# A change to a kernel

A Trainium2 kernel in raw Bass. Each change is traced through the code before it is run; then its result is given, and at the end why.

## The inputs

From the reference program:

~~~python
kernel_name = 'mk_adj_ffn_d2_adj_r2_067f51'
~~~

The reference program's inputs, by name, type and shape:

~~~text
x: float32 [2048, 256]
adj: float32 [2048, 2048]
L0_gnn_W_sa: float32 [256, 256]
L0_gnn_a_sa: float32 [1, 512]
L0_gnn_W_gcnb: float32 [256, 256]
L0_gnn_b_gcnb: float32 [256]
L0_gnn_Wa: float32 [1, 512]
L0_gnn_ba: float32 [1]
L0_gnn_Wb: float32 [1, 512]
L0_gnn_bb: float32 [1]
L0_ffn_gate_w: float32 [256, 8]
L0_ffn_gate_b: float32 [8]
L0_ffn_w1: float32 [8, 256, 1024]
L0_ffn_b1: float32 [8, 1024]
L0_ffn_w2: float32 [8, 1024, 256]
L0_ffn_b2: float32 [8, 256]
L1_gnn_W: float32 [4, 64, 64]
L1_gnn_V: float32 [4, 2, 64, 1]
L1_gnn_enc_bn_gamma: float32 [256]
L1_gnn_enc_bn_beta: float32 [256]
L1_gnn_enc_mlp_W: float32 [256, 256]
L1_gnn_enc_mlp_b: float32 [256]
L1_gnn_enc_mlp_bn_gamma: float32 [256]
L1_gnn_enc_mlp_bn_beta: float32 [256]
L1_gnn_dec_mlp_W: float32 [256, 256]
L1_gnn_dec_mlp_b: float32 [256]
L1_gnn_dec_mlp_bn_gamma: float32 [256]
L1_gnn_dec_mlp_bn_beta: float32 [256]
L1_ffn_Wg: float32 [256, 8]
L1_ffn_bg: float32 [8]
L1_ffn_W1: float32 [8, 256, 1024]
L1_ffn_b1: float32 [8, 1024]
L1_ffn_W2: float32 [8, 1024, 256]
L1_ffn_b2: float32 [8, 256]
~~~

## The kernel

This version passes the check below. Parts that the changes do not touch are left out, as marked.

~~~python
from contextlib import ExitStack
import concourse.bass as bass
from concourse import mybir
F32 = mybir.dt.float32
BF16 = mybir.dt.bfloat16
F32R = mybir.dt.float32r
I32 = mybir.dt.int32
U32 = mybir.dt.uint32
ALU = mybir.AluOpType
ACT = mybir.ActivationFunctionType
AX_X = mybir.AxisListType.X
P = 128
N = 2048
NT = N // P
D = 256
KC = D // P
E = 8
# ... lines 18 to 20 left out
BLK = 256
BT = BLK // P
NB = (TOP * N + E * (BLK - 1)) // BLK
H = 4
DH = D // H
LN_EPS = 1e-5
BN_EPS = 1e-6
ds = bass.ds
VEC_NAMES = ["L1_gnn_enc_bn_gamma", "L1_gnn_enc_bn_beta", "L1_gnn_enc_mlp_b", "L1_gnn_enc_mlp_bn_gamma",
             "L1_gnn_enc_mlp_bn_beta", "L1_gnn_dec_mlp_b", "L1_gnn_dec_mlp_bn_gamma", "L1_gnn_dec_mlp_bn_beta"]
VEC_COL = {name: 8 + KC * i for i, name in enumerate(VEC_NAMES)}
# ... lines 32 to 36 left out
        self.eng, self.sem, self.count = eng, sem, 0
    def did(self, ins):
        ins.then_inc(self.sem, 1)
        self.count += 1
    def settle(self):
        self.eng.wait_ge(self.sem, self.count)
    def link(self, ins):
        self.did(ins)
        self.settle()
# ... lines 46 to 50 left out
def layer_norm_vector(k, dve, chain, var_ready, std_ready, tile_ready, x_ready=None):
# ... lines 52 to 85 left out
def phase_load(k, I):
    nc = k.nc
    RING = 4
    with ExitStack() as ctx:
# ... lines 90 to 94 left out
        ps_adj = ctx.enter_context(nc.psum_tensor("ps_adj", [P, 4, 512], F32))
# ... lines 96 to 102 left out
        dve_done, var_ready, std_ready = k.sem("dve_done_a"), k.sem("var_a"), k.sem("std_a")
# ... lines 104 to 106 left out
        rows = [("L0_gnn_Wa", 0, 4), ("L0_gnn_Wb", 4, 4)] + [(n, VEC_COL[n], KC) for n in VEC_NAMES]
# ... lines 108 to 122 left out
            def _(sp):
                for q in range(4):
                    sp.dma_start(k.x[:, 4 * q:4 * q + 4, :], xv[:, 4 * q:4 * q + 4, :]).then_inc(x_in[q], 16)
                def load(i, u, first):
                    if not first:
                        sp.wait_ge(adj_ps, (i - RING + 1) * GR)
                    sp.dma_start(adj_rows[:, u, :], I["adj"][ds(i * P, P), :]).then_inc(adj_in[u], 16)
                for u in range(RING):
                    load(u, u, True)
                with sp.Fori(1, NT // RING) as g:
                    for u in range(RING):
                        load(g * RING + u, u, False)
                sp.wait_ge(b1_sb, 2)
                sp.dma_start(k.b1_dram, b1_cols[:]).then_inc(b1_out, 16)
                sp.wait_ge(b1_out, 16)
# ... lines 138 to 203 left out
            def _(dve):
                chain = Chain(dve, dve_done)
                layer_norm_vector(k, dve, chain, var_ready, std_ready, tile_ready, x_in)
                with dve.Fori(0, NT) as i:
                    for g in (1, 3):
                        dve.wait_ge(adj_ps, i * GR + g + 1)
                        nc.vector.tensor_copy(k.adjT[:, 4 * g:4 * g + 4, ds(i * P, P)],
                                              ps_adj[:, g, :].rearrange("p (j t) -> p j t", j=4)).then_inc(adj_sb_dve, 1)
def rows_of(I, name, count):
    src = I[name]
# ... lines 214 to 216 left out
def phase_gnn0(k, I):
    nc = k.nc
    HALF = NT // 2
    HW_ = HALF * P
    W = D + 2
    RING = 4
    with ExitStack() as ctx:
        def sb(name, shape, dt=F32):
            return ctx.enter_context(nc.sbuf_tensor(name, shape, dt))
# ... lines 226 to 241 left out
        inv = sb("inv", [P, HALF])
        dve_done, act_done = k.sem("dve_done_b"), k.sem("act_done_b")
        vec_ready, proj_ps, proj_sb = k.sem("vec_ready"), k.sem("proj_ps"), k.sem("proj_sb")
        left_ps, left_sb = k.sem("left_ps"), k.sem("left_sb")
        z_ready, leaky_ready, exp_ready = k.sem("z_ready"), k.sem("leaky_ready"), k.sem("exp_ready")
        edge_ready, edge_used = k.sem("edge_ready"), k.sem("edge_used")
# ... lines 248 to 250 left out
        with ExitStack() as pctx, nc.Block() as block:
            ps_h = pctx.enter_context(nc.psum_tensor("ps_h", [P, 2, 512], F32))
            ps_s = pctx.enter_context(nc.psum_tensor("ps_s", [P, 2, 512], F32))
            ps_left = pctx.enter_context(nc.psum_tensor("ps_left", [P, 4, 512], F32))
# ... lines 255 to 289 left out
            def _(pe):
                pe.wait_ge(vec_ready, 1)
                for n in range(NT):
                    if n >= 2:
                        pe.wait_ge(proj_sb, n - 1)
                    for c in range(KC):
                        nc.tensor.matmul(ps_h[:, n % 2, :], k.xnT[:, c, n * P:(n + 1) * P], k.w_cat[:, c, :],
                                         start=(c == 0), stop=(c == KC - 1))
                    for c in range(KC):
                        ins = nc.tensor.matmul(ps_s[:, n % 2, 0:6], k.xnT[:, c, n * P:(n + 1) * P], vec6[:, c, :],
                                               start=(c == 0), stop=(c == KC - 1))
                    ins.then_inc(proj_ps, 1)
                for q in range(4):
                    for c in range(KC):
                        ins = nc.tensor.matmul(ps_left[:, q, :], left_w[:, c, :], k.xnT[:, c, q * 512:(q + 1) * 512],
                                               start=(c == 0), stop=(c == KC - 1))
                    ins.then_inc(left_ps, 1)
            @block.scalar
            def _(act):
                for q in range(4):
                    act.wait_ge(left_ps, q + 1)
                    nc.scalar.activation(s_left[:, q * 512:(q + 1) * 512], ps_left[:, q, :], ACT.Copy).then_inc(left_sb, 1)
        with ExitStack() as pctx, nc.Block() as block:
            ps = pctx.enter_context(nc.psum_tensor("ps_half", [P, HALF, 512], F32))
            @block.tensor
            def _(pe):
                with pe.Fori(0, 2) as half:
                    for j in range(NT):
                        for i in range(HALF):
                            for part in range(3):
                                ins = nc.tensor.matmul(ps[:, i, 0:W], k.adjT[:, j, ds(half * HW_ + i * P, P)],
# ... lines 321 to 324 left out
                    for j in range(NT):
                        pe.wait_ge(edge_ready, half * NT + j + 1)
                        for i in range(HALF):
                            if j == 0:
                                pe.wait_ge(conv_sb, half * HALF + i + 1)
                            ins = nc.tensor.matmul(ps[:, i, 0:D + 1], ebuf[:, j % RING, i * P:(i + 1) * P], hA[:, j, :],
# ... lines 331 to 334 left out
            def _(act):
                with act.Fori(0, 2) as half:
                    def z_of(j):
# ... lines 338 to 340 left out
                        nc.scalar.activation(zbuf[:, j % 2, :], s_left[:, ds(half * HW_, HW_)], ACT.Identity,
                                             bias=s_right[:, j:j + 1]).then_inc(z_ready, 1)
# ... lines 343 to 413 left out
def block_norm(k, name):
    nc = k.nc
    with ExitStack() as ctx, nc.Block() as block:
        ps_xn = ctx.enter_context(nc.psum_tensor("ps_xn_" + name, [P, 2, 512], F32))
        dve_done, var_ready, std_ready = k.sem("dve_done_" + name), k.sem("var_" + name), k.sem("std_" + name)
        tile_ready, pair_ps, pair_sb = k.sem("tile_" + name), k.sem("pair_ps_" + name), k.sem("pair_sb_" + name)
        @block.vector
        def _(dve):
            layer_norm_vector(k, dve, Chain(dve, dve_done), var_ready, std_ready, tile_ready)
        @block.scalar
        def _(act):
            layer_norm_sqrt(k, act, var_ready, std_ready)
            transpose_xn_scalar(k, act, ps_xn, pair_ps, pair_sb)
        @block.tensor
        def _(pe):
            transpose_xn_tensor(k, pe, ps_xn, tile_ready, pair_ps, pair_sb)
def phase_route(k, layer):
    nc = k.nc
    name = f"r{layer}"
    with ExitStack() as ctx:
        def sb(nm, shape, dt=F32):
            return ctx.enter_context(nc.sbuf_tensor(f"{nm}_{name}", shape, dt))
# ... lines 436 to 450 left out
        ps_l = ctx.enter_context(nc.psum_tensor("ps_l" + name, [P, 512], F32))
# ... lines 452 to 454 left out
        dve_done, slots_ready, scattered = k.sem("dve_done_" + name), k.sem("slots_" + name), k.sem("scattered_" + name)
        flat = lambda t: t.rearrange("p n e -> p (n e)")
        with nc.Block() as block:
            @block.tensor
            def _(pe):
                for n in range(NT):
                    for c in range(KC):
                        ins = nc.tensor.matmul(ps_l[:, n * E:(n + 1) * E], k.xnT[:, c, n * P:(n + 1) * P],
                                               k.gate_w[:, layer, c, :], start=(c == 0), stop=(c == KC - 1))
                ins.then_inc(logit_ps, 1)
                pe.wait_ge(hot_ready, 1)
                nc.tensor.matmul(ps_c[:, 0, 0:NT * E], k.before[:], flat(both[:]), start=True, stop=True)
                nc.tensor.matmul(ps_c[:, 1, 0:NT * E], k.ones[:], flat(both[:]), start=True, stop=True).then_inc(count_ps, 1)
            @block.scalar
            def _(act):
                act.wait_ge(shifted, 1)
                nc.scalar.activation(flat(prob[:]), flat(prob[:]), ACT.Exp).then_inc(exped, 1)
                if layer == 0:
                    act.wait_ge(diff_ready, 1)
                    nc.scalar.activation(k.pair_w[:, :, 1], k.pair_w[:, :, 1], ACT.Exp).then_inc(diff_exp, 1)
# ... lines 475 to 545 left out
            def _(pool):
                pool.wait_ge(slots_ready, 1)
                for n in range(NT):
                    for c in range(TOP):
                        pool.indirect_dma_start(out=k.slots_in, out_offset=bass.IndirectOffsetOnAxis(ap=k.slot[:, c, n:n + 1], axis=0),
                                                in_=k.xn[:, n, :], in_offset=None).then_inc(scattered, 16)
                pool.wait_ge(scattered, 16 * TOP * NT)
# ... lines 553 to 557 left out
def phase_experts(k, layer, w1, w2, b2):
    nc = k.nc
    name = f"x{layer}"
    HC = FT // 2
    PAIRS = FT // 2
    with ExitStack() as ctx:
        def sb(nm, shape, dt=F32):
            return ctx.enter_context(nc.sbuf_tensor(f"{nm}_{name}", shape, dt))
# ... lines 566 to 571 left out
        rows = sb("rows", [P, 2, BT, D])
# ... lines 573 to 576 left out
        ps_t = ctx.enter_context(nc.psum_tensor("ps_t" + name, [P, 512], F32))
        ps_h = ctx.enter_context(nc.psum_tensor("ps_h" + name, [P, FT, BLK], F32))
        ps_y = ctx.enter_context(nc.psum_tensor("ps_y" + name, [P, BT, 512], F32))
# ... lines 580 to 595 left out
        with nc.Block() as block:
            @block.sync
            def _(sp):
                def step(b, u, past, one, two):
# ... lines 600 to 614 left out
                    sp.dma_start(b2_sb[:, u, :], b2[ds(e, 1), :].to_broadcast([P, D])).then_inc(w2_in[u], 16)
                run(step, sp)
            @block.tensor
            def _(pe):
                def turn(b, u, past, one):
                    pe.wait_ge(rows_in[u], 16 * (past + 1))
                    if one:
                        pe.wait_ge(rows_split, b)
                    for c in range(KC):
                        for s in range(BT):
                            ins = nc.tensor.transpose(ps_t[:, c * BLK + s * P:c * BLK + (s + 1) * P],
                                                      rows[:, u, s, c * P:(c + 1) * P], k.ident[:])
                    ins.then_inc(turned, 1)
                def products(b, u, past, one, more):
                    pe.wait_ge(rows_split, b + 1)
                    for m in range(FT):
# ... lines 631 to 634 left out
                        part = slice(m * P, (m + 1) * P)
                        for c in range(KC):
                            ins = split_products(nc, ps_h[:, m, :], (w1_hi[:, c, part], w1_lo[:, c, part]),
                                                 (rows_hi[:, u, c, :], rows_lo[:, u, c, :]), c == 0, c == KC - 1)
                        if m % 2 == 1:
                            ins.then_inc(hid_ps, 1)
                    if more:
                        turn(b + 1, 1 - u, past + u, True)
                    for m in range(FT):
# ... lines 644 to 647 left out
                        for s in range(BT):
                            if one and m == 0:
                                pe.wait_ge(y_sb, (b - 1) * BT + s + 1)
                            part = slice(s * P, (s + 1) * P)
                            ins = split_products(nc, ps_y[:, s, 0:D], (hid_hi[:, m, part], hid_lo[:, m, part]),
                                                 (w2_hi[:, m, :], w2_lo[:, m, :]), m == 0, m == FT - 1)
                        if m % HC == HC - 1:
                            ins.then_inc(y_ps, 1)
# ... lines 656 to 663 left out
            def _(act):
                def high_w1(b, u, past, one):
                    act.wait_ge(w1_in[u], 32 * (past + 1))
                    for h in range(2):
                        if one:
                            act.wait_ge(hid_ps, (b - 1) * PAIRS + 2 * h + 2)
                        chunk = slice(h * HC * P, (h + 1) * HC * P)
                        nc.scalar.activation(w1_hi[:, :, chunk], w1_sb[:, u, :, chunk], ACT.Copy).then_inc(w1_high, 1)
                def high_w2(b, u, past, h, one):
                    act.wait_ge(w2_in[u], 32 * (past + 1))
                    if one:
                        act.wait_ge(y_ps, (b - 1) * 2 + h + 1)
                    chunk = slice(h * HC, (h + 1) * HC)
                    nc.scalar.activation(w2_hi[:, chunk, :], w2_sb[:, u, chunk, :], ACT.Copy).then_inc(w2_high, 1)
# ... lines 678 to 682 left out
                def step(b, u, past, one, two, more=True):
                    for m in range(FT):
# ... lines 685 to 688 left out
                        nc.scalar.activation(hid[:, m, :], ps_h[:, m, :], ACT.Relu, bias=b1_sb[:, u, m:m + 1]).then_inc(hid_full, 1)
# ... lines 690 to 705 left out
            def _(dve):
# ... lines 707 to 711 left out
                def low_w1(b, u, past):
                    for h in range(2):
                        dve.wait_ge(w1_high, b * 2 + h + 1)
                        chunk = slice(h * HC * P, (h + 1) * HC * P)
                        v.tensor_tensor(w1_lo[:, :, chunk], w1_sb[:, u, :, chunk], w1_hi[:, :, chunk].bitcast(F32),
                                        ALU.subtract).then_inc(w1_split, 1)
                def low_w2(b, u, h):
                    dve.wait_ge(w2_high, b * 2 + h + 1)
                    chunk = slice(h * HC, (h + 1) * HC)
                    v.tensor_tensor(w2_lo[:, chunk, :], w2_sb[:, u, chunk, :], w2_hi[:, chunk, :].bitcast(F32),
                                    ALU.subtract).then_inc(w2_split, 1)
                def step(b, u, past, one, two, more=True):
# ... lines 724 to 734 left out
                    if more:
                        low_rows(b + 1, 1 - u)
                        low_w1(b + 1, 1 - u, past + u)
                        low_w2(b + 1, 1 - u, 0)
                    dve.wait_ge(w2_in[u], 32 * (past + 1))
                    dve.wait_ge(y_ps, b * 2 + 2)
                    if two:
                        dve.wait_ge(res_out[u], 16 * past)
                    for s in range(BT):
                        v.tensor_tensor(res[:, u, s, :], ps_y[:, s, 0:D], b2_sb[:, u, :], ALU.add).then_inc(y_sb, 1)
# ... lines 745 to 749 left out
                with dve.Fori(1, NB // 2) as g:
# ... lines 751 to 754 left out
            def _(pool):
                def step(b, u, past, one, two):
                    pool.wait_ge(y_sb, (b + 1) * BT)
                    pool.dma_start(k.slots_out[ds(b * BLK, BLK), :].rearrange("(s p) d -> p s d", p=P), res[:, u]).then_inc(res_out[u], 16)
                run(step, pool)
                pool.wait_ge(res_out[0], 16 * (NB // 2 + 1))
                pool.wait_ge(res_out[1], 16 * (NB // 2))
def phase_combine(k, layer, out=None):
    nc = k.nc
    name = f"c{layer}"
    RING = 4
    with ExitStack() as ctx, nc.Block() as block:
        got = ctx.enter_context(nc.sbuf_tensor("got_" + name, [P, RING, TOP, D], F32))
        fetched = [k.sem(f"fetched{u}_{name}") for u in range(RING)]
        added, stored = k.sem("added_" + name), k.sem("stored_" + name)
        @block.gpsimd
        def _(pool):
            for n in range(NT):
                if n >= RING:
                    pool.wait_ge(added, TOP * (n - RING + 1))
                for c in range(TOP):
                    pool.indirect_dma_start(out=got[:, n % RING, c, :], out_offset=None, in_=k.slots_out,
                                            in_offset=bass.IndirectOffsetOnAxis(ap=k.slot[:, c, n:n + 1], axis=0)).then_inc(fetched[n % RING], 16)
        @block.vector
        def _(dve):
            for n in range(NT):
                dve.wait_ge(fetched[n % RING], 32 * (n // RING + 1))
                for c in range(TOP):
                    if c:
                        dve.wait_ge(added, TOP * n + c)
                    nc.vector.scalar_tensor_tensor(out=k.x[:, n, :], in0=got[:, n % RING, c, :], scalar=k.pair_w[:, n, c:c + 1],
                                                   in1=k.x[:, n, :], op0=ALU.mult, op1=ALU.add).then_inc(added, 1)
        if out is not None:
            ov = out.rearrange("(n p) d -> p n d", p=P)
            @block.sync
            def _(sp):
                for q in range(4):
                    sp.wait_ge(added, TOP * 4 * (q + 1))
                    sp.dma_start(ov[:, 4 * q:4 * q + 4, :], k.x[:, 4 * q:4 * q + 4, :]).then_inc(stored, 16)
                sp.wait_ge(stored, 64)
def phase_gnn1_project(k, I, g):
    nc = k.nc
    with ExitStack() as ctx, nc.Block() as block:
        def sb(name, shape, dt=F32):
            return ctx.enter_context(nc.sbuf_tensor(name, shape, dt))
        head_w = sb("head_w", [P, KC, DH])
        head_v = sb("head_v", [P, KC, 2, DH])
        score_v = sb("score_v", [P, KC, 2])
        junk = sb("junk1", [P, DH])
        f1w = sb("f1w", [P, H, P])
        own_w = sb("own_w", [P, KC, P + 2])
        mlp_rows = sb("mlp_rows", [P, 2, KC, D])
# ... lines 807 to 812 stand in the diff
        g.f1_sb = f1_sb
        WIN = 6
        @block.sync
        def _(sp):
            sp.dma_start(head_w[:], I["L1_gnn_W"].rearrange("(c g) d e -> (g d) c e", g=2)).then_inc(w_in, 16)
            for half in range(2):
                sp.dma_start(head_v[half * DH:(half + 1) * DH].rearrange("p c s e -> p c (s e)"),
# ... lines 820 to 825 stand in the diff
            nc.gpsimd.memset(own_w[:], 0.0).then_inc(zeroed, 1)
            nc.gpsimd.memset(g.near[:, :, DH:2 * DH], 1.0).then_inc(ones_ready, 1)
            pool.wait_ge(ones_ready, 1)
        @block.vector
        def _(dve):
            v = nc.vector
            chain = Chain(dve, dve_done)
            dve.wait_ge(w_in, 16 * (WIN - 1))
            dve.wait_ge(zeroed, 2)
            for c in range(KC):
                for s in range(2):
                    chain.link(v.tensor_tensor_reduce(out=junk[:], in0=head_w[:, c, :], in1=head_v[:, c, s, :], scale=1.0, scalar=0.0,
                                                      op0=ALU.mult, op1=ALU.add, accum_out=score_v[:, c, s:s + 1]))
            for c in range(KC):
                for q in range(2):
                    part = slice(q * DH, (q + 1) * DH)
                    chain.did(v.tensor_copy(own_w[part, c, q * DH:(q + 1) * DH], head_w[part, c, :]))
                    chain.did(v.tensor_copy(own_w[part, c, P + q:P + q + 1], score_v[part, c, 1:2]))
                    chain.did(v.tensor_scalar(f1w[part, 2 * c + q, :], k.ones[part, :], score_v[part, c, 0:1], None, ALU.mult))
            chain.settle()
            v.engine_nop().then_inc(w_ready, 1)
            for n in range(NT):
                dve.wait_ge(proj_ps, n + 1)
                pv = ps_p[:, n % 2, 0:KC * (P + 2)].rearrange("p (c w) -> p c w", c=KC)
                v.tensor_copy(k.xn[:, n, :].rearrange("p (c w) -> p c w", c=KC), pv[:, :, 0:P]).then_inc(dve_done, 1)
                v.tensor_scalar(g.f2_half[:, n, :].rearrange("p (c w) -> p c w", c=KC), pv[:, :, P:P + 2], 0.5, None,
                                ALU.mult).then_inc(proj_sb, 1)
        @block.tensor
        def _(pe):
            pe.wait_ge(w_in, 16 * (WIN - 1))
            pe.wait_ge(w_ready, 1)
            for l in range(2):
                if l:
                    pe.wait_ge(turned_sb, l)
                for kc in range(KC):
                    for oc in range(KC):
                        ins = nc.tensor.transpose(ps_w[:, 0, kc * D + oc * P:kc * D + (oc + 1) * P], mlp_rows[:, l, oc, kc * P:(kc + 1) * P], k.ident[:])
                ins.then_inc(turned, 1)
            for c in range(KC):
                ins = nc.tensor.transpose(ps_w[:, 1, c * P:(c + 1) * P], own_w[:, c, 0:P], k.ident[:])
            ins.then_inc(turned, 1)
            for n in range(NT):
                if n >= 2:
                    pe.wait_ge(proj_sb, n - 1)
                for c in range(KC):
                    ins = nc.tensor.matmul(ps_p[:, n % 2, c * (P + 2):(c + 1) * (P + 2)], k.xnT[:, c, n * P:(n + 1) * P], own_w[:, c, :],
                                           start=True, stop=True)
                ins.then_inc(proj_ps, 1)
            for h in range(H):
                for q in range(4):
                    if h:
                        pe.wait_ge(f1_sb, 4 * (h - 1) + q + 1)
                    nc.tensor.matmul(ps_f[:, q, :], f1w[:, h, :], k.xnT[:, h // 2, q * 512:(q + 1) * 512],
                                     start=True, stop=True).then_inc(f1_ps, 1)
        @block.scalar
        def _(act):
            s = nc.scalar
            for l in range(2):
                act.wait_ge(turned, l + 1)
                s.activation(g.mlp_wT[:, l].rearrange("p c n -> p (c n)"), ps_w[:, 0, :], ACT.Copy).then_inc(turned_sb, 1)
            act.wait_ge(turned, 3)
            s.activation(g.head_wT[:].rearrange("p c n -> p (c n)"), ps_w[:, 1, 0:KC * P], ACT.Copy).then_inc(turned_sb, 1)
            for h in range(H):
                for q in range(4):
                    act.wait_ge(f1_ps, 4 * h + q + 1)
# ... lines 891 to 942 stand in the diff
            dve.sem_inc(sum_free, 2)
# ... lines 944 to 956 stand in the diff
            def divide(hp):
                chain.settle()
# ... lines 959 to 973 stand in the diff
                chain.settle()
                for piece in range(N // CH):
                    invert(1, piece)
# ... lines 977 to 984 stand in the diff
        tmp = ctx.enter_context(nc.sbuf_tensor("tmp_" + name, [P, KC], F32))
        scale = ctx.enter_context(nc.sbuf_tensor("scale_" + name, [P, KC], F32))
        shift = ctx.enter_context(nc.sbuf_tensor("shift_" + name, [P, KC], F32))
# ... lines 988 to 1005 stand in the diff
                chain.settle()
                v.tensor_scalar(var[:], mv[:, :, 1], BN_EPS, None, ALU.add).then_inc(var_ready, 1)
                norms[0] += 1
                dve.wait_ge(std_ready, norms[0])
                link(v.reciprocal(scale[:], std[:]))
                rstd_of(chain, v, scale[:], var[:], tmp[:], None)
# ... lines 1012 to 1065 stand in the diff
    with ExitStack() as ctx, nc.Block() as block:
        ps = ctx.enter_context(nc.psum_tensor("ps_back", [P, 4, 512], F32))
        back_ps, back_sb = k.sem("back_ps"), k.sem("back_sb")
        @block.tensor
        def _(pe):
            for n in range(NT):
                if n >= 4:
                    pe.wait_ge(back_sb, n - 3)
                for c in range(KC):
                    ins = nc.tensor.matmul(ps[:, n % 4, c * P:(c + 1) * P], k.xnT[:, c, n * P:(n + 1) * P], g.head_wT[:, c, :],
                                           start=True, stop=True)
                ins.then_inc(back_ps, 1)
        @block.scalar
        def _(act):
            for n in range(NT):
                act.wait_ge(back_ps, n + 1)
                nc.scalar.activation(k.xn[:, n, :], ps[:, n % 4, 0:D], ACT.Copy).then_inc(back_sb, 1)
def phase_residual(k):
    nc = k.nc
    with ExitStack() as ctx, nc.Block() as block:
        ps = ctx.enter_context(nc.psum_tensor("ps_res", [P, 4, 512], F32))
        res_ps, res_sb = k.sem("res_ps"), k.sem("res_sb")
        @block.tensor
        def _(pe):
            for n in range(NT):
                if n >= 4:
                    pe.wait_ge(res_sb, n - 3)
                for c in range(KC):
                    ins = nc.tensor.transpose(ps[:, n % 4, c * P:(c + 1) * P], k.xnT[:, c, n * P:(n + 1) * P], k.ident[:])
                ins.then_inc(res_ps, 1)
        @block.vector
        def _(dve):
            for n in range(NT):
                dve.wait_ge(res_ps, n + 1)
                nc.vector.tensor_tensor(k.x[:, n, :], k.x[:, n, :], ps[:, n % 4, 0:D], ALU.add).then_inc(res_sb, 1)
def gnn1(k, I):
    nc = k.nc
    with ExitStack() as ctx:
        def sb(name, shape, dt=F32):
# ... lines 1105 to 1110 stand in the diff
        g.head_wT = sb("head_wT", [P, KC, P])
        g.near = sb("near", [P, g.RING, 2 * DH])
        phase_gnn1_project(k, I, g)
        g.edge = sb("edge", [P, g.RING, N])
        g.inv = sb("inv1", [P, KC, N])
        phase_attend(k, g, "enc", True)
        phase_mlp(k, g, "enc_mlp", 0, VEC_COL["L1_gnn_enc_bn_gamma"], VEC_COL["L1_gnn_enc_mlp_b"], VEC_COL["L1_gnn_enc_mlp_bn_gamma"])
        phase_back(k, g)
        phase_attend(k, g, "dec", False)
        phase_mlp(k, g, "dec_mlp", 1, None, VEC_COL["L1_gnn_dec_mlp_b"], VEC_COL["L1_gnn_dec_mlp_bn_gamma"])
        phase_residual(k)
def build(nc, I, out, stop=99):
    with ExitStack() as ctx:
        def sb(name, shape, dt=F32):
            return ctx.enter_context(nc.sbuf_tensor(name, shape, dt))
# ... lines 1126 to 1134 left out
        k.sem = new_sem
        k.slots_in = nc.dram_tensor("slots_in", [NB * BLK, D], F32).ap()
        k.slots_out = nc.dram_tensor("slots_out", [NB * BLK, D], F32).ap()
        k.b1_dram = nc.dram_tensor("b1_dram", [P, 2, E * FT], F32).ap()
        k.x = sb("x", [P, NT, D])
        k.xn = sb("xn", [P, NT, D])
        k.xnT = sb("xnT", [P, KC, N])
        k.adjT = sb("adjT", [P, NT, N], BF16)
        k.ident, k.ones, k.before = sb("ident", [P, P]), sb("ones", [P, P]), sb("before", [P, P])
        k.iota_i, k.iota = sb("iota_i", [P, 32], I32), sb("iota", [P, 32])
        k.vec = sb("vec", [P, VEC_ROWS])
# ... lines 1146 to 1149 left out
        k.slot = sb("slot", [P, TOP, NT], I32)
        k.expert = sb("expert", [P, NB], I32)
        with ExitStack() as gctx:
            k.w_cat = gctx.enter_context(nc.sbuf_tensor("w_cat", [P, KC, 2 * D], F32))
            k.a_sa = gctx.enter_context(nc.sbuf_tensor("a_sa", [P, 2 * D], F32))
            k.b_gcnb = gctx.enter_context(nc.sbuf_tensor("b_gcnb", [P, D], F32))
            k.type_bias = gctx.enter_context(nc.sbuf_tensor("type_bias", [P, 2], F32))
# ... lines 1157 to 1180 left out
def kernel(**inputs):
# ... lines 1182 to 1186 left out
    for name in INPUTS:
        a = np.ascontiguousarray(inputs[name])
        arrays[f"in_{name}"] = a
        aps[name] = nc.dram_tensor(f"in_{name}", a.shape, mybir.dt.from_np(a.dtype), kind="ExternalInput").ap()
    out = nc.dram_tensor("out", (N, D), F32, kind="ExternalOutput").ap()
# ... lines 1192 to 1194 left out
~~~

## The check

Each version is built for the chip and then run in the instruction-level simulator with its race detector on. The run must end, and the outputs must be finite and agree with the reference within bounds. A version can fail by a data race, a semaphore race, a deadlock, NaN or inf, wrong values, a read of memory that it has not written, or a refusal by the build. The simulator fills memory that was never written with NaN and refuses most reads of bytes that still belong to an earlier tile.

## Change 1, to the kernel above

~~~diff
--- before.py
+++ after.py
@@ -807,6 +807,7 @@
         ps_w = ctx.enter_context(nc.psum_tensor("ps_w", [P, 2, 512], F32))
         ps_p = ctx.enter_context(nc.psum_tensor("ps_p", [P, 2, 512], F32))
         ps_f = ctx.enter_context(nc.psum_tensor("ps_f", [P, 4, 512], F32))
+        x_away = k.sem("x_away")
         w_in, zeroed, dve_done, w_ready = k.sem("w_in_p"), k.sem("zeroed_p"), k.sem("dve_done_p"), k.sem("w_ready_p")
         turned, turned_sb, proj_ps, proj_sb = k.sem("turned_p"), k.sem("turned_sb_p"), k.sem("proj_ps_p"), k.sem("proj_sb_p")
         f1_ps, f1_sb, ones_ready = k.sem("f1_ps"), k.sem("f1_sb"), k.sem("ones_ready_p")
@@ -820,6 +821,8 @@
                              I["L1_gnn_V"].rearrange("(c g) s e o -> g c (s e o)", g=2)[half:half + 1].to_broadcast([DH, KC, 2 * DH])).then_inc(w_in, 16)
             sp.dma_start(mlp_rows[:, 0], I["L1_gnn_enc_mlp_W"].rearrange("(c p) n -> p c n", p=P)).then_inc(w_in, 16)
             sp.dma_start(mlp_rows[:, 1], I["L1_gnn_dec_mlp_W"].rearrange("(c p) n -> p c n", p=P)).then_inc(w_in, 16)
+            sp.dma_start(k.x_dram, k.x[:]).then_inc(x_away, 16)
+            sp.wait_ge(x_away, 16)
         @block.gpsimd
         def _(pool):
             nc.gpsimd.memset(f1w[:], 0.0).then_inc(zeroed, 1)
@@ -891,52 +894,90 @@
                     s.activation(g.f1[:, h, q * 512:(q + 1) * 512], ps_f[:, q, :], ACT.Copy).then_inc(f1_sb, 1)
 def phase_attend(k, g, name, first):
     nc = k.nc
+    KEPT = g.KEPT
+    M = len(KEPT)
+    computed = [j for j in range(NT) if first or j not in KEPT]
+    C = len(computed)
+    steps = [(q, j) for q in range(2) for j in range(NT)]
+    def nth(q, j):
+        return q * C + computed.index(j)
+    def nth_kept(q, j):
+        return q * M + KEPT.index(j)
     with ExitStack() as ctx, nc.Block() as block:
         ps = ctx.enter_context(nc.psum_tensor("ps_att_" + name, [P, 2, N], F32))
         tanh_ready, exp_ready, edge_ready, edge_free = (k.sem(s + name) for s in ("tanh_", "exp_", "edge_r_", "edge_f_"))
         near_ready, sum_free, inv_done = k.sem("near_" + name), k.sem("sum_free_" + name), k.sem("inv_" + name)
-        divided = k.sem("divided_" + name)
+        divided, kept_free = k.sem("divided_" + name), k.sem("kept_f_" + name)
+        kept_moved = [k.sem(f"kept_moved{u}_{name}") for u in range(2)]
+        @block.sync
+        def _(sp):
+            with sp.Fori(0, H // 2) as hp:
+                for q in range(2):
+                    for j in KEPT:
+                        m = nth_kept(q, j)
+                        if first:
+                            sp.wait_ge(edge_ready, hp * (2 * NT) + (q * NT + j + 1))
+                            sp.dma_start(k.kept_dram[ds(hp * (2 * M) + m, 1)].rearrange("o p t -> p (o t)"), g.kept[:, m % 2, :]).then_inc(kept_moved[m % 2], 16)
+                        else:
+                            sp.wait_ge(kept_free, hp * (2 * M) + (m + 1))
+                            sp.dma_start(g.kept[:, m % 2, :], k.kept_dram[ds(hp * (2 * M) + m, 1)].rearrange("o p t -> p (o t)")).then_inc(kept_moved[m % 2], 16)
+            for u in range(2):
+                sp.wait_ge(kept_moved[u], 16 * H * M // 2)
         @block.scalar
         def _(act):
             with act.Fori(0, H // 2) as hp:
                 def tanh_of(q, j):
-                    s = hp * (2 * NT) + (q * NT + j)
-                    slot = j % g.RING
+                    c = nth(q, j)
                     act.wait_ge(g.f1_sb, 4 * H)
-                    act.wait_ge(edge_free, s + 1)
-                    nc.scalar.activation(g.edge[:, slot, :], g.f1[:, ds(hp * 2 + q, 1), :].rearrange("p o t -> p (o t)"), ACT.Tanh,
+                    act.wait_ge(edge_free, hp * (2 * C) + (c + 1))
+                    nc.scalar.activation(g.edge[:, c % g.RING, :], g.f1[:, ds(hp * 2 + q, 1), :].rearrange("p o t -> p (o t)"), ACT.Tanh,
                                          scale=0.5, bias=g.f2_half[:, j, ds(hp * 2 + q, 1)]).then_inc(tanh_ready, 1)
                 def exp_of(q, j):
-                    act.wait_ge(tanh_ready, hp * (2 * NT) + (q * NT + j + 1))
-                    nc.scalar.activation(g.edge[:, j % g.RING, :], g.edge[:, j % g.RING, :], ACT.Exp, scale=0.5).then_inc(exp_ready, 1)
-                steps = [(q, j) for q in range(2) for j in range(NT)]
-                tanh_of(0, 0)
-                for i, (q, j) in enumerate(steps):
-                    if i + 1 < len(steps):
-                        tanh_of(*steps[i + 1])
+                    c = nth(q, j)
+                    act.wait_ge(tanh_ready, hp * (2 * C) + (c + 1))
+                    nc.scalar.activation(g.edge[:, c % g.RING, :], g.edge[:, c % g.RING, :], ACT.Exp, scale=0.5).then_inc(exp_ready, 1)
+                mine = [(q, j) for q in range(2) for j in computed]
+                tanh_of(*mine[0])
+                for i, (q, j) in enumerate(mine):
+                    if i + 1 < len(mine):
+                        tanh_of(*mine[i + 1])
                     exp_of(q, j)
         @block.gpsimd
         def _(pool):
             with pool.Fori(0, H // 2) as hp:
-                for q in range(2):
-                    for j in range(NT):
-                        s = hp * (2 * NT) + (q * NT + j)
-                        pool.wait_ge(edge_free, s + 1)
-                        nc.gpsimd.tensor_copy(g.near[:, j % g.RING, 0:DH], k.xn[:, j, ds((hp * 2 + q) * DH, DH)]).then_inc(near_ready, 1)
+                for i, (q, j) in enumerate(steps):
+                    qq, jj = steps[i - g.RING]
+                    wrap = 1 if i < g.RING else 0
+                    if jj in computed:
+                        pool.wait_ge(edge_free, hp * (2 * C) + (nth(qq, jj) - wrap * 2 * C + 1 + g.RING))
+                    else:
+                        pool.wait_ge(kept_free, hp * (2 * M) + (nth_kept(qq, jj) - wrap * 2 * M + 1 + 2))
+                    nc.gpsimd.tensor_copy(g.near[:, j % g.RING, 0:DH], k.xn[:, j, ds((hp * 2 + q) * DH, DH)]).then_inc(near_ready, 1)
         @block.tensor
         def _(pe):
             pe.sem_inc(edge_free, g.RING)
+            pe.sem_inc(kept_free, 2)
             with pe.Fori(0, H // 2) as hp:
-                for q in range(2):
-                    pe.wait_ge(sum_free, hp * 2 + (q + 1))
-                    for j in range(NT):
-                        s = hp * (2 * NT) + (q * NT + j)
-                        pe.wait_ge(near_ready, s + 1)
-                        pe.wait_ge(edge_ready, s + 1)
-                        for i in range(4):
-                            ins = nc.tensor.matmul(ps[:, q, i * 512:(i + 1) * 512], g.near[:, j % g.RING, :],
-                                                   g.edge[:, j % g.RING, i * 512:(i + 1) * 512], start=(j == 0), stop=(j == NT - 1))
-                        ins.then_inc(edge_free, 1)
+                for q, j in steps:
+                    if j == 0:
+                        pe.wait_ge(sum_free, hp * 2 + (q + 1))
+                    pe.wait_ge(near_ready, hp * (2 * NT) + (q * NT + j + 1))
+                    if j in computed:
+                        pe.wait_ge(edge_ready, hp * (2 * C) + (nth(q, j) + 1))
+                    else:
+                        m = nth_kept(q, j)
+                        pe.wait_ge(kept_moved[m % 2], hp * (16 * M) + 16 * (m // 2 + 1))
+                    edge = g.kept[:, nth_kept(q, j) % 2, :] if j in KEPT else g.edge[:, nth(q, j) % g.RING, :]
+                    for i in range(4):
+                        chunk = slice(i * 512, (i + 1) * 512)
+                        if first:
+                            ins = nc.tensor.matmul(ps[:, q, chunk], g.near[:, j % g.RING, :], edge[:, chunk],
+                                                   start=(j == 0), stop=(j == NT - 1))
+                        else:
+                            half = slice(i % 2 * DH, i % 2 * DH + DH)
+                            ins = nc.tensor.matmul(ps[half, q, chunk], g.near[:, j % g.RING, 0:DH], edge[:, chunk],
+                                                   start=(j == 0), stop=(j == NT - 1))
+                    ins.then_inc(edge_free if j in computed else kept_free, 1)
         @block.vector
         def _(dve):
             v = nc.vector
@@ -944,13 +985,17 @@
             chain = Chain(dve, inv_done)
             CH = 256
             def copy_out(hp, q):
-                dve.wait_ge(edge_free, (2 * hp + q + 1) * NT + g.RING)
+                dve.wait_ge(edge_free, (2 * hp + q + 1) * C + g.RING)
                 rows = slice(q * DH, (q + 1) * DH)
                 if first:
                     chain.did(v.tensor_scalar(g.inv[rows, hp, :], ps[DH:2 * DH, q, :], 1e-30, None, ALU.max))
                     v.tensor_copy(k.xnT[rows, hp, :], ps[0:DH, q, :]).then_inc(sum_free, 1)
                 else:
-                    v.tensor_tensor(k.xnT[rows, hp, :], ps[0:DH, q, :], g.inv[rows, hp, :], ALU.mult).then_inc(sum_free, 1)
+                    chunks = lambda t, odd: t.rearrange("p (a b t) -> p a b t", b=2, t=512)[:, :, odd, :]
+                    for odd in range(2):
+                        ins = v.tensor_tensor(chunks(k.xnT[rows, hp, :], odd), chunks(ps[odd * DH:(odd + 1) * DH, q, :], odd),
+                                              chunks(g.inv[rows, hp, :], odd), ALU.mult)
+                    ins.then_inc(sum_free, 1)
             def invert(hp, piece):
                 part = slice(piece * CH, (piece + 1) * CH)
                 chain.did(v.reciprocal(g.inv[:, hp, part], g.inv[:, hp, part]))
@@ -959,15 +1004,25 @@
                 dve.wait_ge(sum_free, 2 * hp + 4)
                 v.tensor_tensor(k.xnT[:, hp, :], k.xnT[:, hp, :], g.inv[:, hp, :], ALU.mult).then_inc(divided, 1)
             for h in range(H):
-                for j in range(NT):
-                    dve.wait_ge(exp_ready, h * NT + j + 1)
-                    v.tensor_tensor(g.edge[:, j % g.RING, :], g.edge[:, j % g.RING, :], k.adjT[:, j, :], ALU.mult).then_inc(edge_ready, 1)
-                    if h and j == 2:
+                for turn, j in enumerate(computed):
+                    n = h * C + turn
+                    dve.wait_ge(exp_ready, n + 1)
+                    slot = g.edge[:, n % g.RING, :]
+                    masked = slot
+                    if j in KEPT:
+                        m = h * M + KEPT.index(j)
+                        masked = g.kept[:, m % 2, :]
+                        if m >= 2:
+                            last = (m - 2) // M * NT + KEPT[(m - 2) % M]
+                            dve.wait_ge(edge_free, last + 1 + g.RING)
+                            dve.wait_ge(kept_moved[m % 2], 16 * (m // 2))
+                    v.tensor_tensor(masked, slot, k.adjT[:, j, :], ALU.mult).then_inc(edge_ready, 1)
+                    if h and turn == 2:
                         copy_out((h - 1) // 2, (h - 1) % 2)
                         chain.settle()
-                    if first and h == 2 and 4 <= j < 4 + N // CH:
-                        invert(0, j - 4)
-                    if first and h == 2 and j == 4 + N // CH:
+                    if first and h == 2 and 4 <= turn < 4 + N // CH:
+                        invert(0, turn - 4)
+                    if first and h == 2 and turn == 4 + N // CH:
                         divide(0)
             copy_out(1, 1)
             if first:
@@ -977,8 +1032,10 @@
                 divide(1)
 def phase_mlp(k, g, name, layer, pre_gamma, bias, gamma):
     nc = k.nc
+    CH = 512
+    pieces = [(q, c) for q in range(N // CH) for c in range(KC)]
     with ExitStack() as ctx, nc.Block() as block:
-        stats = ctx.enter_context(nc.sbuf_tensor("stats_" + name, [P, KC, 4, 6], F32))
+        stats = ctx.enter_context(nc.sbuf_tensor("stats_" + name, [P, KC, N // CH, 6], F32))
         mv = ctx.enter_context(nc.sbuf_tensor("mv_" + name, [P, KC, 2], F32))
         var = ctx.enter_context(nc.sbuf_tensor("var_" + name, [P, KC], F32))
         std = ctx.enter_context(nc.sbuf_tensor("std_" + name, [P, KC], F32))
@@ -988,18 +1045,26 @@
         ps = ctx.enter_context(nc.psum_tensor("ps_mlp_" + name, [P, KC, N], F32))
         dve_done, var_ready, std_ready = k.sem("dve_done_" + name), k.sem("var_" + name), k.sem("std_" + name)
         neg_ready, neg_exp, x_ready, mlp_ps = k.sem("neg_" + name), k.sem("neg_exp_" + name), k.sem("x_ready_" + name), k.sem("mlp_ps_" + name)
+        biased, sum_ready = k.sem("biased_" + name), k.sem("sum_" + name)
         low, high = g.edge[:, 0:KC, :], g.edge[:, KC:2 * KC, :]
         pre_elu = pre_gamma is None
+        past = len(pieces) if pre_elu else 0
+        part = lambda t, q, c: t[:, c, q * CH:(q + 1) * CH]
+        if pre_elu:
+            x_back = k.sem("x_back")
+            @block.sync
+            def _(sp):
+                sp.dma_start(k.x[:], k.x_dram).then_inc(x_back, 16)
+                sp.wait_ge(x_back, 16)
         @block.vector
         def _(dve):
             v = nc.vector
             chain = Chain(dve, dve_done)
             link = chain.link
             norms = [0]
-            def batch_norm(col):
-                for c in range(KC):
-                    for q in range(4):
-                        chain.did(v.bn_stats(stats[:, c, q, :], k.xnT[:, c, q * 512:(q + 1) * 512]))
+            def piece_stats(src, q, c):
+                chain.did(v.bn_stats(stats[:, c, q, :], part(src, q, c)))
+            def scale_and_shift(col):
                 chain.settle()
                 for c in range(KC):
                     chain.did(v.bn_aggr(mv[:, c, :], stats[:, c]))
@@ -1012,54 +1077,88 @@
                 link(v.tensor_tensor(scale[:], scale[:], k.vec[:, col:col + KC], ALU.mult))
                 link(v.tensor_tensor(shift[:], mv[:, :, 0], scale[:], ALU.mult))
                 link(v.tensor_tensor(shift[:], k.vec[:, col + KC:col + 2 * KC], shift[:], ALU.subtract))
-                for c in range(KC):
-                    chain.did(v.tensor_scalar(k.xnT[:, c, :], k.xnT[:, c, :], scale[:, c:c + 1], shift[:, c:c + 1], ALU.mult, ALU.add))
-                chain.settle()
             if pre_elu:
-                for c in range(KC):
-                    v.tensor_scalar(low[:, c, :], k.xnT[:, c, :], 0.0, None, ALU.min).then_inc(neg_ready, 1)
-                for c in range(KC):
-                    link(v.tensor_scalar(k.xnT[:, c, :], k.xnT[:, c, :], 0.0, None, ALU.max))
-                    dve.wait_ge(neg_exp, c + 1)
-                    link(v.scalar_tensor_tensor(out=k.xnT[:, c, :], in0=low[:, c, :], scalar=-1.0, in1=k.xnT[:, c, :], op0=ALU.add, op1=ALU.add))
+                maxed = {}
+                def open_elu(i):
+                    x = part(k.xnT, *pieces[i])
+                    v.tensor_scalar(part(low, *pieces[i]), x, 0.0, None, ALU.min).then_inc(neg_ready, 1)
+                    chain.did(v.tensor_scalar(x, x, 0.0, None, ALU.max))
+                    maxed[i] = chain.count
+                open_elu(0)
+                for i in range(len(pieces)):
+                    if i + 1 < len(pieces):
+                        open_elu(i + 1)
+                    x = part(k.xnT, *pieces[i])
+                    dve.wait_ge(dve_done, maxed[i])
+                    dve.wait_ge(neg_exp, i + 1)
+                    v.scalar_tensor_tensor(out=x, in0=part(low, *pieces[i]), scalar=-1.0, in1=x, op0=ALU.add, op1=ALU.add).then_inc(x_ready, 1)
             else:
-                batch_norm(pre_gamma)
-            v.engine_nop().then_inc(x_ready, 1)
-            done = KC if pre_elu else 0
-            dve.wait_ge(mlp_ps, KC)
+                for q, c in pieces:
+                    piece_stats(k.xnT, q, c)
+                scale_and_shift(pre_gamma)
+                for q, c in pieces:
+                    x = part(k.xnT, q, c)
+                    v.tensor_scalar(x, x, scale[:, c:c + 1], shift[:, c:c + 1], ALU.mult, ALU.add).then_inc(x_ready, 1)
+            def lower(i):
+                q, c = pieces[i]
+                dve.wait_ge(biased, i + 1)
+                if pre_elu and i == 0:
+                    dve.wait_ge(x_ready, len(pieces))
+                v.tensor_scalar(part(low, q, c), part(high, q, c), 0.0, None, ALU.min).then_inc(neg_ready, 1)
+            summed = {}
+            lower(0)
+            for i in range(len(pieces)):
+                if i + 1 < len(pieces):
+                    lower(i + 1)
+                y = part(high, *pieces[i])
+                dve.wait_ge(sum_ready, i + 1)
+                dve.wait_ge(neg_exp, past + i + 1)
+                chain.did(v.scalar_tensor_tensor(out=y, in0=part(low, *pieces[i]), scalar=-1.0, in1=y, op0=ALU.add, op1=ALU.add))
+                summed[i] = chain.count
+                if i:
+                    dve.wait_ge(dve_done, summed[i - 1])
+                    piece_stats(high, *pieces[i - 1])
+            chain.settle()
+            piece_stats(high, *pieces[-1])
+            scale_and_shift(gamma)
             for c in range(KC):
-                v.tensor_scalar(low[:, c, :], ps[:, c, :], k.vec[:, bias + c:bias + c + 1], 0.0, ALU.add, ALU.min).then_inc(neg_ready, 1)
-            for c in range(KC):
-                link(v.tensor_scalar(high[:, c, :], ps[:, c, :], k.vec[:, bias + c:bias + c + 1], 0.0, ALU.add, ALU.max))
-                link(v.tensor_tensor(k.xnT[:, c, :], k.xnT[:, c, :], high[:, c, :], ALU.add))
-                dve.wait_ge(neg_exp, done + c + 1)
-                link(v.scalar_tensor_tensor(out=k.xnT[:, c, :], in0=low[:, c, :], scalar=-1.0, in1=k.xnT[:, c, :], op0=ALU.add, op1=ALU.add))
-            batch_norm(gamma)
+                chain.did(v.tensor_scalar(k.xnT[:, c, :], high[:, c, :], scale[:, c:c + 1], shift[:, c:c + 1], ALU.mult, ALU.add))
+            chain.settle()
         @block.scalar
         def _(act):
             s = nc.scalar
-            done = 0
             if pre_elu:
-                for c in range(KC):
-                    act.wait_ge(neg_ready, c + 1)
-                    s.activation(low[:, c, :], low[:, c, :], ACT.Exp).then_inc(neg_exp, 1)
-                done = KC
+                for i in range(len(pieces)):
+                    act.wait_ge(neg_ready, i + 1)
+                    s.activation(part(low, *pieces[i]), part(low, *pieces[i]), ACT.Exp).then_inc(neg_exp, 1)
             else:
                 act.wait_ge(var_ready, 1)
                 s.activation(std[:], var[:], ACT.Sqrt).then_inc(std_ready, 1)
-            for c in range(KC):
-                act.wait_ge(neg_ready, done + c + 1)
-                s.activation(low[:, c, :], low[:, c, :], ACT.Exp).then_inc(neg_exp, 1)
+            def add_bias(i):
+                q, c = pieces[i]
+                act.wait_ge(mlp_ps, i + 1)
+                s.activation(part(high, q, c), part(ps, q, c), ACT.Identity, bias=k.vec[:, bias + c:bias + c + 1]).then_inc(biased, 1)
+            add_bias(0)
+            for i, (q, c) in enumerate(pieces):
+                if i + 1 < len(pieces):
+                    add_bias(i + 1)
+                act.wait_ge(neg_ready, past + i + 1)
+                s.activation(part(low, q, c), part(low, q, c), ACT.Exp).then_inc(neg_exp, 1)
             act.wait_ge(var_ready, 1 if pre_elu else 2)
             s.activation(std[:], var[:], ACT.Sqrt).then_inc(std_ready, 1)
+        @block.gpsimd
+        def _(pool):
+            for i, (q, c) in enumerate(pieces):
+                pool.wait_ge(neg_ready, past + i + 1)
+                y = part(high, q, c)
+                nc.gpsimd.scalar_tensor_tensor(out=y, in0=y, scalar=0.0, in1=part(k.xnT, q, c), op0=ALU.max, op1=ALU.add).then_inc(sum_ready, 1)
         @block.tensor
         def _(pe):
-            pe.wait_ge(x_ready, 1)
-            for oc in range(KC):
-                for q in range(4):
-                    for kc in range(KC):
-                        ins = nc.tensor.matmul(ps[:, oc, q * 512:(q + 1) * 512], g.mlp_wT[:, layer, kc, oc * P:(oc + 1) * P],
-                                               k.xnT[:, kc, q * 512:(q + 1) * 512], start=(kc == 0), stop=(kc == KC - 1))
+            for q, c in pieces:
+                pe.wait_ge(x_ready, KC * (q + 1))
+                for kc in range(KC):
+                    ins = nc.tensor.matmul(part(ps, q, c), g.mlp_wT[:, layer, kc, c * P:(c + 1) * P], part(k.xnT, q, kc),
+                                           start=(kc == 0), stop=(kc == KC - 1))
                 ins.then_inc(mlp_ps, 1)
 def phase_back(k, g):
     nc = k.nc
@@ -1105,6 +1204,10 @@
             return ctx.enter_context(nc.sbuf_tensor(name, shape, dt))
         g = Shared()
         g.RING = 4
+        g.KEPT = list(range(1, NT - g.RING, 2))
+        k.kept_dram = nc.dram_tensor("kept_dram", [H * len(g.KEPT), P, N], F32).ap()
+        k.x_dram = nc.dram_tensor("x_dram", [P, NT, D], F32).ap()
+        g.kept = k.x[:].rearrange("p (u m) d -> p u (m d)", u=2)
         g.f1 = sb("f1", [P, H, N])
         g.f2_half = sb("f2_half", [P, NT, H])
         g.mlp_wT = sb("mlp_wT", [P, 2, KC, D])
~~~

### Trace

1. The diff, hunk by hunk:
- project: semaphore `x_away`; SP copies `k.x` to `k.x_dram` and waits 16.
- attend: `KEPT`, `computed`, `nth`, `nth_kept`; new SP program moving `g.kept` to or from `kept_dram`; semaphores `kept_free` and `kept_moved[2]`; ACT, Pool, PE and DVE indices recounted.
- attend, `first=False`: 64-row outputs in two halves of `ps`; `copy_out` in two instructions.
- mlp: 8 pieces of 512; bias on ACT, residual add on Pool; `biased`, `sum_ready`; `x_back` reload in dec.
- gnn1: `KEPT`, two DRAM tensors, `g.kept` as a view of `k.x`.

2. Constants. `range(1, 12, 2)` gives KEPT = 1,3,5,7,9,11, so M=6. In enc, computed is all 16 and C=16. In dec, computed is 0,2,4,6,8,10,12,13,14,15 and C=10. `g.kept` is [128, 2, 2048] fp32 over `k.x` [128,16,256]; 8*256=2048 fits exactly. No SBUF is added: `stats` is still 4 chunks.

3. Is `k.x` saved before it becomes `g.kept`? `gnn1` sets `k.x_dram` and `g.kept` before it calls `phase_gnn1_project`. SP there issues the copy and runs `sp.wait_ge(x_away, 16)` before the block ends; full 16 means landed, by the Trainium skill's DMA page. No printed line of the project phase writes `k.x`. The reload is in dec's mlp, after dec's attend, where PE's `kept_moved` waits cover every load, and `phase_residual` reads `k.x` only in the next block. In between, `phase_mlp` enc and `phase_back` do not name `k.x`.

4. Enc ring of kept slots. Kept number m uses slot m%2. For m=0 and 1 there is no wait, and the slot is already saved. For m=2, last = 0*16+KEPT[0]=1, so the wait is `edge_free` >= 1+1+4=6: 4 initial plus steps 0 and 1, hence PE has read it. The second wait is `kept_moved[0]` >= 16, one store out. For m=23: m-2=21, last=3*16+KEPT[3]=55, wait 60; `kept_moved[1]` >= 176, after eleven stores of odd m. SP's store of m waits `edge_ready` hp*32+q*16+j+1, the count that DVE gives at that step. Only one store per semaphore is in flight, since store m needs DVE's write m, which waited for store m-2. SP ends on 16*4*6//2=192, and 12 stores per slot give 192.

5. Could the edge slot be reused under DVE's kept multiplication, which reads `slot` but writes `g.kept`? Slot reuse by `tanh_of` waits `edge_free` c+1, meaning PE finished step c-4; PE's step waited that step's `edge_ready`, which the multiplication itself raises. Closed.

6. Dec counts. ACT uses slot c%4 with c in 0..19 per hp; DVE uses n=h*10+turn. 20%4=0, so the two agree across hp. ACT waits hp*20+c+1 with 4 preset. PE waits `edge_ready` hp*20+nth+1, in the order DVE multiplies. `copy_out` waits (2hp+q+1)*10+4; steps 12..15 of each half are computed and follow all kept steps, so the count implies the whole half on the in-order PE.

7. Dec loads. SP waits `kept_free` hp*12+m+1 with 2 preset: m=0 needs 1, m=2 needs 3, which is step m=0 done. m=11 needs 12, ten kept steps done, the last of them m=9 in the same slot. PE waits `kept_moved[m%2]` hp*96+16*(m//2+1); six loads per slot per hp are 96. Load m+2 is issued only after PE consumed m, so no two loads share a semaphore in flight. Parity survives hp since 12 is even.

8. Pool's `near` ring, dec. i=0: steps[-4] is (1,12), nth=16, 16-20+1+4=1, met by the preset. At hp=1 the wait is 21: 17 completions, the last being nth 16, right. i=5: previous (0,1) is kept, nth_kept 0, wait `kept_free` 3, meaning PE finished it. i=6: previous (0,2), nth 1, wait 6, two completions. Last i=31: previous (1,11), nth_kept 11, wait 14. No cycle: Pool for i needs only PE step i-4. Enc reduces to i+1.

9. Half-width matmuls. lhsT is `near[:, slot, 0:DH]`, 64 columns; output starts at partition 0 or 64, allowed column positions. Chunk i is bank i of half q, so each bank holds one group, start at j=0. `copy_out` takes even chunks from rows 0..63 and odd chunks from rows 64..127, the matching layout; `(a b t)` = 2*2*512. One PSUM input and one SBUF input per instruction. `sum_free` is on the second of two DVE instructions; that queue is strict FIFO, and the second covers completion of the first's earlier reads. PE works on the other four banks meanwhile.

10. Do kept edges hold the right values for dec? `f1`, `f2_half` and `adjT` are not rewritten in the printed lines between, and both passes use the same tanh, exp and mask; order hp*12+q*6+idx matches on store and load.

11. mlp, enc. Stats of `xnT`, then the in-place scaling raises `x_ready` per piece; PE waits 2*(q+1) and reads both c of that q. Output piece (q,c) is one bank. `add_bias(i)` waits `mlp_ps` i+1, writes `high`; DVE `lower` waits `biased`, writes `low`, raises `neg_ready`; ACT exponentiates `low` in place; Pool, after the same `neg_ready`, rewrites `high` as max(high,0)+x. Does Pool overwrite `high` before `lower` reads it? `neg_ready` is `lower`'s own completion. DVE's sum waits `sum_ready` and `neg_exp`. Pool touches SBUF only, not `ps`. The result is ELU(y)+x as before.

12. mlp, dec. ELU pieces: `maxed[i]` and `neg_exp` i+1 guard each sum; `past`=8 offsets the second half. `lower(0)` waits `x_ready` 8, so `low` is not rewritten under a pending read. Deadlock? ACT runs add_bias(0), add_bias(1), then exp 0, while DVE runs lower(0), lower(1), sum 0; lower(i+1) needs biased i+2, issued before exp i. `x_ready` 8 needs only earlier DVE work. No cycle.

13. Second norm: `piece_stats(high, i-1)` waits `summed[i-1]`; the last follows `settle`. Rewriting `scale` and `xnT` comes after `sum_ready` 8, and PE's reads ended before `biased` 8. The last scaling reads settled `high`.

14. Build questions: `scalar_tensor_tensor` on Pool, and "o p t -> p (o t)" with o of size 1. The Trainium skill does not say whether Pool takes that instruction; o adds no stride of its own. `new_sem` is not shown, so the 12 added semaphores cannot be totalled against the 256 on the core, of which some are reserved.

15. No ordering fault stands. The riskiest access is the reuse of `k.x` as kept ring, closed by `dve.wait_ge(kept_moved[m % 2], 16 * (m // 2))`, the `edge_free` wait and `x_away`. What remains is the legality of Pool's instruction. The forecast is a pass.

Verdict before the run: it passes the check (chance of passing: 77 in 100).

### Result

The version was refused by the build.

~~~text
ValueError: I-6857: Engine Pool is invalid for TensorScalarPtr instruction. Must be DVE. A scalar_tensor_tensor runs only on the Vector engine (DVE), and the compiler refuses the program. Use nc.vector.scalar_tensor_tensor
  line 1273, in build: gnn1(k, I)
  line 1220, in gnn1: phase_mlp(k, g, "enc_mlp", 0, VEC_COL["L1_gnn_enc_bn_gamma"], VEC_COL["L1_gnn_enc_mlp_b"], VEC_COL["L1_gnn_enc_mlp_bn_gamma"])
  line 1149, in phase_mlp: @block.gpsimd
  line 1154, in _: nc.gpsimd.scalar_tensor_tensor(out=y, in0=y, scalar=0.0, in1=part(k.xnT, q, c), op0=ALU.max, op1=ALU.add).then_inc(sum_ready, 1)
~~~

## Trying a fix

The build refuses `nc.gpsimd.scalar_tensor_tensor` in `phase_mlp`: instruction TensorScalarPtr is invalid on engine Pool and must be on DVE. Step 14 raised the question and left it open. The change set this off by giving Pool the fused residual line, with `op0=ALU.max` and `op1=ALU.add`, that raises `sum_ready`. The traceback ends in "enc_mlp", the first call; "dec_mlp" runs the same line. No other printed Pool line uses the instruction. A repair must form max(`high`, 0) + `xnT` on DVE, after `lower` has read `high` and before the exponential sum. Placed at the end of `lower`, the line follows the `biased` wait and the read of `high` on one queue. `sum_ready` still counts one per piece, and the bias on ACT and the eight-piece pipeline stay.

~~~diff
--- before.py
+++ after.py
@@ -1106,4 +1106,6 @@
                     dve.wait_ge(x_ready, len(pieces))
                 v.tensor_scalar(part(low, q, c), part(high, q, c), 0.0, None, ALU.min).then_inc(neg_ready, 1)
+                y = part(high, q, c)
+                v.scalar_tensor_tensor(out=y, in0=y, scalar=0.0, in1=part(k.xnT, q, c), op0=ALU.max, op1=ALU.add).then_inc(sum_ready, 1)
             summed = {}
             lower(0)
@@ -1147,10 +1149,4 @@
             act.wait_ge(var_ready, 1 if pre_elu else 2)
             s.activation(std[:], var[:], ACT.Sqrt).then_inc(std_ready, 1)
-        @block.gpsimd
-        def _(pool):
-            for i, (q, c) in enumerate(pieces):
-                pool.wait_ge(neg_ready, past + i + 1)
-                y = part(high, q, c)
-                nc.gpsimd.scalar_tensor_tensor(out=y, in0=y, scalar=0.0, in1=part(k.xnT, q, c), op0=ALU.max, op1=ALU.add).then_inc(sum_ready, 1)
         @block.tensor
         def _(pe):
~~~

The refused instruction now stands on DVE, as the message asks. `biased` i+1 implies `mlp_ps` i+1 and PE's `x_ready` wait, so both `high` and `xnT` are ready for the new line. `sum_ready` i+1 still precedes the second sum, and `lower` waits on nothing new, so no cycle arises. No space or semaphore is added. The remaining risk is a fault in the large rest of the change, such as the kept ring or the 64-row outputs, hidden by the refusal. Chance of passing: 83 in 100.

The patched version passed the check.

The run confirms that with the fused line on DVE the version builds and passes; the patched version was not run on a chip. The patch cures the fault. It gives up Pool's part in `phase_mlp`, and with it the residual add beside DVE. "A repair must form max(`high`, 0) + `xnT` on DVE" is too strong: only the fused instruction has to leave Pool. The printed code shows no other place to mend.

## Why change 1 failed

The rule comes from the message: `scalar_tensor_tensor` is built for the Vector engine alone, whatever memory its operands lie in. No semaphore or buffer plays a part. Before the change the max, the residual add and the exponential sum in `phase_mlp` all stood on DVE, as `v.tensor_scalar`, `v.tensor_tensor` and `v.scalar_tensor_tensor`, so the rule was never touched.

On a chip. The build refuses this version, so no program exists and nothing reaches a chip.

The trace in hindsight. Step 14 reached the deciding place and pursued it no further. Step 15 again called the legality of Pool's instruction what remains, yet forecast a pass. Step 11 had checked the ordering of that line against `neg_ready` and its memory side, "Pool touches SBUF only", which does not settle whether Pool takes the instruction.

The printed code gave a signal: the fused multiply-add of `phase_combine` stands on `nc.vector.scalar_tensor_tensor`, while the Pool lines printed in the passing version are memsets and DMAs, with `nc.gpsimd.tensor_copy` in attend. The skill's GPSIMD page describes a `TENSOR_TENSOR` add and lists `memset` and `tensor_copy`, and its Vector page names `scalar_tensor_tensor`. None of this proves a refusal, but it makes the line the first suspect.

The patched version leaves the protocols of steps 4, 6, 7 and 8 unchanged, and it passed with them. The 12 added semaphores of step 14 stay 12, since `sum_ready` is kept and now raised by DVE.

To carry over. When a change puts a fused instruction on Pool that the passing code issues only on the Vector engine, check that Pool accepts that instruction, apart from whether its operands lie in SBUF. Here the builder takes `scalar_tensor_tensor` on DVE alone.
